# A change to a kernel

A Trainium2 kernel in Tile. Each change is traced through the code before it is run; then its result is given, and at the end why.

## The inputs

From the reference program:

~~~python
kernel_name = 'mk_gnn_resnorm_d1_gnn_r8_859a8e'
_drawn_inputs = setup_inputs
def setup_inputs(seed: int=0):
    np.random.seed(seed)
    _w = jnp.asarray
    def _rec_inputs():
        import jax
        import jax.numpy as jnp
        _gk = jax.random.key(seed)
        x = -0.0003713 + 1 * jax.random.normal(jax.random.fold_in(_gk, 1), (12500, 128), jnp.float32)
        src = jax.random.randint(jax.random.fold_in(_gk, 2), (200000,), 0, 12500, jnp.int32)
        dst = jax.random.randint(jax.random.fold_in(_gk, 3), (200000,), 0, 12500, jnp.int32)
        _o = jnp.argsort(dst, stable=True)
        src = src[_o]
        dst = dst[_o]
        edge_type_8 = jax.random.randint(jax.random.fold_in(_gk, 12), (200000,), 0, 8, jnp.int32)
        return (x, src, dst, edge_type_8)
    x, src, dst, edge_type_8 = _rec_inputs()
    def _L0_gnn_setup():
        import jax, jax.numpy as jnp
        import numpy as np
        N_NODES = 12500
        N_EDGES = 200000
        HIDDEN = 128
        N_REL = 8
        N_BASES = 8
        N_LAYERS = 2
        def _rgcn_conv(x, src, dst, et, basis, comp, root, bias):
            W = jnp.einsum('rb,bio->rio', comp, basis)
            xw = jnp.einsum('ni,rio->nro', x, W)
            msgs = xw[src, et]
            seg = dst * N_REL + et
            summed = jax.ops.segment_sum(msgs, seg, num_segments=N_NODES * N_REL)
            cnt = jax.ops.segment_sum(jnp.ones((msgs.shape[0],), x.dtype), seg, num_segments=N_NODES * N_REL)
            mean = summed / jnp.maximum(cnt, 1.0)[:, None]
            agg = mean.reshape(N_NODES, N_REL, HIDDEN).sum(axis=1)
            return agg + x @ root + bias
        key = jax.random.key(seed)
        ks = jax.random.split(key, 8)
        x = jax.random.normal(ks[0], (N_NODES, HIDDEN), dtype=jnp.float32)
        edge_index = jax.random.randint(ks[1], (2, N_EDGES), 0, N_NODES, dtype=jnp.int64)
        edge_type = jax.random.randint(ks[2], (N_EDGES,), 0, N_REL, dtype=jnp.int64)
        s = 1.0 / np.sqrt(HIDDEN)
        basis = jax.random.normal(ks[3], (N_LAYERS, N_BASES, HIDDEN, HIDDEN), dtype=jnp.float32) * s
        comp = jax.random.normal(ks[4], (N_LAYERS, N_REL, N_BASES), dtype=jnp.float32) * (1.0 / np.sqrt(N_BASES))
        root = jax.random.normal(ks[5], (N_LAYERS, HIDDEN, HIDDEN), dtype=jnp.float32) * s
        bias = jnp.zeros((N_LAYERS, HIDDEN), dtype=jnp.float32)
        return {'x': x, 'edge_index': edge_index, 'edge_type': edge_type, 'basis': basis, 'comp': comp, 'root': root, 'bias': bias}
    _L0_gnn_all = _L0_gnn_setup()
    _L0_gnn_in = {k: v for k, v in _L0_gnn_all.items() if k in ('basis', 'comp', 'root', 'bias')}
    del _L0_gnn_all
    return {'x': x, 'src': src, 'dst': dst, 'edge_type_8': edge_type_8, 'L0_gnn_basis': _L0_gnn_in['basis'], 'L0_gnn_comp': _L0_gnn_in['comp'], 'L0_gnn_root': _L0_gnn_in['root'], 'L0_gnn_bias': _L0_gnn_in['bias']}
def setup_inputs(seed=0):
    import zlib
    import numpy as np
    out = dict(_drawn_inputs(seed))
    spreads = {'L0_gnn_bias': (0.0, 0.1)}
    factors = {}
    for name, (base, spread) in spreads.items():
        noise = np.random.default_rng([zlib.crc32(name.encode()), seed]).standard_normal(out[name].shape)
        drawn = base * np.exp(spread * noise) if base else spread * noise
        out[name] = jnp.asarray(drawn.astype(out[name].dtype))
    for name, factor in factors.items():
        out[name] = (out[name] * factor).astype(out[name].dtype)
    return out
~~~

## The kernel

This version passes the check below. Parts that the changes do not touch are left out, as marked.

~~~python
from contextlib import ExitStack
import concourse.bass as bass
import concourse.tile as tile
from concourse import mybir
from concourse.masks import make_identity
from concourse._compat import with_exitstack
F32 = mybir.dt.float32
F16 = mybir.dt.float16
I32 = mybir.dt.int32
AF = mybir.ActivationFunctionType
ALU = mybir.AluOpType
AX = mybir.AxisListType
PSUM = bass.MemoryType.PSUM
DRAM = bass.MemoryType.DRAM
# ... lines 15 to 28 left out
):
    nc = tc.nc
    P = 128
    N, D = x.shape
    E = src.shape[0]
    L, NB = basis.shape[0], basis.shape[1]
    R = comp.shape[1]
    NT = (N + P - 1) // P
    G = 4
    NACC = 2
    T = -(-E // (P * G)) * G
    NG = T // G
# ... lines 41 to 45 left out
    const = ctx.enter_context(tc.tile_pool(name="g_const", bufs=1))
    dram = ctx.enter_context(tc.tile_pool(name="g_dram", bufs=1, space=DRAM))
    src_i = const.tile([P, T], I32, name="src_i")
    key_f = const.tile([P, T], F32, name="key_f")
# ... lines 50 to 52 left out
    with tc.tile_pool(name="g_edges", bufs=1) as ep:
# ... lines 54 to 65 left out
        nc.vector.scalar_tensor_tensor(key_f, fa, float(R), etf, op0=ALU.mult, op1=ALU.add)
# ... lines 67 to 72 left out
        nc.vector.scalar_tensor_tensor(hk_f, fb, float(R), etf, op0=ALU.mult, op1=ALU.add)
    ident = const.tile([P, P], F32, name="ident")
# ... lines 75 to 88 left out
    eps = const.tile([P, 1], F32, name="eps")
# ... lines 90 to 99 left out
    w_sb = const.tile([P, L, R + 1, D], F32, name="w_sb")
    bias_sb = const.tile([P, L, D], F32, name="bias_sb")
# ... lines 102 to 105 left out
    def weights():
        with tc.tile_pool(name="g_wload", bufs=1) as wp:
# ... lines 108 to 112 left out
            for l in range(L):
                b_sb = wp.tile([P, NB, D], F32, name="b_sb")
# ... lines 115 to 124 left out
        NF = N // P
        half = NF // 2
# ... lines 127 to 130 left out
    def edges(l, table, cnt):
        AHEAD = 3
        with ExitStack() as es:
            gp = es.enter_context(tc.tile_pool(name=f"g_gp{l}", bufs=AHEAD + 2))
            wk = es.enter_context(tc.tile_pool(name=f"g_wk{l}", bufs=2))
# ... lines 136 to 147 left out
            for g in range(NG):
# ... lines 149 to 153 left out
                same = wk.tile([P, G, P], F32, name="same", bufs=3)
                nc.vector.tensor_tensor(same, pk, key_f[:, ts].unsqueeze(2).to_broadcast([P, G, P]),
                                        op=ALU.is_equal)
                if l == 0:
# ... lines 158 to 171 left out
                    half = NT * R // 2
# ... lines 173 to 194 left out
    def nodes(l, h_sb):
        last = l == L - 1
        with ExitStack() as es:
            sp = es.enter_context(tc.tile_pool(name=f"g_sp{l}", bufs=2))
            wk = es.enter_context(tc.tile_pool(name=f"g_nw{l}", bufs=2))
            pt_p = es.enter_context(tc.tile_pool(name=f"g_pt{l}", bufs=2, space=PSUM))
            po_p = es.enter_context(tc.tile_pool(name=f"g_po{l}", bufs=2, space=PSUM))
            for nt in range(NT):
# ... lines 203 to 215 left out
                for r0 in range(0, R + 1, 4):
                    r1 = min(r0 + 4, R + 1)
                    pt = pt_p.tile([P, 4, P], F32, name=f"pt{r0}", bufs=2)
# ... lines 219 to 226 left out
                po = po_p.tile([P, D], F32, name="po")
# ... lines 228 to 239 left out
                st = wk.tile([P, nc.vector.BN_STATS_DIM], F32, name="st")
# ... lines 241 to 249 left out
    with tc.tile_pool(name="g_cntp", bufs=1, space=PSUM) as cp:
        cnt = cp.tile([P, 2, 512], F32, name="cnt")
        with tc.tile_pool(name="g_zp", bufs=1) as zp:
# ... lines 253 to 258 left out
        half = NT * R // 2
# ... lines 260 to 265 left out
class Plan:
    def __init__(self, tc, lanes):
# ... lines 268 to 271 left out
        for kind, n in lanes.items():
            for i in range(n):
                self.sems[kind, i] = tc.alloc_semaphore(f"s_{kind}{i}")
# ... lines 275 to 280 left out
    def add(self, eng, emit, reads=(), writes=(), lane=None, n=1):
        raw, war = {}, {}
        writes = list(writes) + [c for c in reads if c[0] in self.banks]
        def need(d, op):
            proc, at = self.ops[op][0:2]
# ... lines 286 to 314 left out
        for d, exact in ((raw, True), (war, False)):
            for p, at in d.items():
                if known.get(p, 0) >= at or waits.get(p, 0) >= at:
                    continue
                if p in self.signals and not exact:
                    later = [a for a in self.signals[p] if a >= at]
                    at = min(later) if later else at
                waits[p] = max(at, waits.get(p, 0))
# ... lines 323 to 327 left out
        for p, at in waits.items():
# ... lines 329 to 334 left out
        at = self.count[proc]
# ... lines 336 to 338 left out
        self.ops.append((proc, at, eng, emit, waits))
    seen = None
    last = None
    banks = ("ps", "py", "po", "pt", "ct")
    def emit(self):
        value = {e: {a: i + 1 for i, a in enumerate(sorted(s))} for e, s in self.signals.items()}
        for proc, at, eng, emit, waits in self.ops:
            for p, a in sorted(waits.items(), key=str):
                self.engines[eng].wait_ge(self.sems[p], value[p][a] if p in value else a)
            ins = emit()
            if proc != eng:
                for x in ins if isinstance(ins, list) else [ins]:
                    x.then_inc(self.sems[proc], 16)
            elif at in value[eng]:
                ins.then_inc(self.sems[eng], 1)
        for p in self.last:
            self.engines["SP"].wait_ge(self.sems[p], self.count[p])
# ... lines 356 to 362 stand in the diff
        return self.tiles[i], (self.name, i)
@with_exitstack
def ordered_path(
    ctx: ExitStack,
    tc: tile.TileContext,
    bad: bass.AP,
    x: bass.AP,
    src: bass.AP,
    dst: bass.AP,
    et: bass.AP,
    basis: bass.AP,
    comp: bass.AP,
    root: bass.AP,
    bias: bass.AP,
    out: bass.AP,
):
    nc = tc.nc
    P = 128
    N, D = x.shape
    E = src.shape[0]
    L, NB = basis.shape[0], basis.shape[1]
    R = comp.shape[1]
    NT = (N + P - 1) // P
    K = P // R
    T = -(-E // P)
    LAST = E - (T - 1) * P
    B = -(-T // P)
    BF = T // P
    TL = T - BF * P
    Q = 4
    NQ = -(-T // Q)
    G = 8
    NG = -(-T // G)
    GB = P // G
    HALO = 48
    C = P + 2 * HALO
# ... lines 399 to 412 stand in the diff
    kr = keep([P, B * P], F32, "kr")
    w = keep([P, B * P], F32, "w")
# ... lines 415 to 422 stand in the diff
    id_h = keep([P, P], F16, "id_h")
# ... lines 424 to 434 stand in the diff
    small = {n: keep([P, 1], t, n) for n, t in (
        ("nb_i", I32), ("nb_n", F32), ("p_in", I32), ("p_inf", F32), ("p_g", I32), ("p_gf", F32),
# ... lines 437 to 468 stand in the diff
    lsp = keep([P, 2], F32, "lsp")
    own = keep([P, B, GB], F32, "own")
    off = keep([P, B], F32, "off")
    o2 = keep([P, B], F32, "o2")
    nb_f = keep([1, 1], F32, "nb_f")
    plan = Plan(tc, {"hw": 8, "aq": 4, "gq": 3})
    plan.seen, plan.last = {}, {}
    def vec(emit, reads=(), writes=()):
        plan.add("DVE", emit, reads, writes)
    def act(emit, reads=(), writes=()):
        plan.add("ACT", emit, reads, writes)
    def pe(emit, reads=(), writes=()):
        plan.add("PE", emit, reads, writes)
    def pool(emit, reads=(), writes=()):
        plan.add("POOL", emit, reads, writes)
    def load(out_t, in_t, reads=(), writes=(), q="SP"):
        e = nc.sync if q == "SP" else nc.scalar
        plan.add(q, lambda: e.dma_start(out_t, in_t), reads, writes, lane="hw" if q == "SP" else "aq")
    def copy(out_t, in_t, reads, writes):
        act(lambda: nc.scalar.activation(out_t, in_t, AF.Copy), reads, writes)
    rows_g = {}
    def gather(l, q):
        if q >= NQ:
            return
        t, cell = rows_r.take()
        rows_g[l, q] = (t, cell)
        ids = idx if l == 0 else idy
        def emit():
            return [nc.gpsimd.indirect_dma_start(
                out=t[:, i - q * Q, :], out_offset=None, in_=x if l == 0 else y_d,
                in_offset=bass.IndirectOffsetOnAxis(ap=ids[:, i:i + 1], axis=0))
                for i in range(q * Q, min((q + 1) * Q, T))]
# ... lines 501 to 507 stand in the diff
        def emit0():
            return nc.vector.tensor_scalar(w_sb[:, l, r, :], b_sb[:, l, 0, :], comp_sb[:, c0:c0 + 1], None,
                                           op0=ALU.mult)
        vec(emit0, [("b_sb", l), "comp"], [("w", l, r)])
        for b in range(1, NB):
            vec(lambda b=b: nc.vector.scalar_tensor_tensor(
                w_sb[:, l, r, :], b_sb[:, l, b, :], comp_sb[:, c0 + b:c0 + b + 1], w_sb[:, l, r, :],
                op0=ALU.mult, op1=ALU.add), [], [("w", l, r)])
    def rows(a, t0, n, c0, c1):
        return bass.AP(tensor=a.tensor, offset=a.offset + t0 * P + c0, ap=[[P, n], [1, c1 - c0]])
    def blocks(a, b0, b1, c0, c1):
        return bass.AP(tensor=a.tensor, offset=a.offset + b0 * P * P + c0,
                       ap=[[P, P], [P * P, b1 - b0], [1, c1 - c0]])
# ... lines 521 to 531 left out
    def start():
# ... lines 533 to 542 left out
        vec(lambda: nc.vector.memset(src_i[:, BF, :], 0), [], [("pad", "src")])
        vec(lambda: nc.vector.memset(ex[:, BF, :], R), [], [("pad", "ex")])
        vec(lambda: nc.vector.tensor_scalar(ident, jmp, 0.0, None, op0=ALU.is_equal), ["jmp"], ["ident"])
        for q, a, t, nm in (("ACT", dst, dx, "dx"), ("SP", et, ex, "ex")):
            load(t[0:1, 0, HALO:], rows(a, 0, 1, 0, P + HALO), [], [(nm, 0, 1)], q)
            load(t[1:113, 0, :], rows(a, 1, 112, -HALO, P + HALO), [], [(nm, 0, 2)], q)
            load(t[113:P, 0, :], rows(a, 113, P - 113, -HALO, P + HALO), [], [(nm, 0, 3)], q)
        load(src_i[:, 1:BF, :], blocks(src, 1, BF, 0, P), [], [("src", b) for b in range(1, BF)])
        load(src_i[:TL - 1, BF, :], rows(src, BF * P, TL - 1, 0, P), [("pad", "src")], [("src", BF)])
        load(src_i[TL - 1:TL, BF, :LAST], rows(src, T - 1, 1, 0, LAST), [("pad", "src")], [("src", BF, 1)])
        load(comp_sb, bass.AP(tensor=comp.tensor, offset=comp.offset, ap=[[0, P], [1, L * R * NB]]), [],
             ["comp"], "ACT")
        load(b_sb[:, 0], basis[0].rearrange("b i o -> i b o"), [], [("b_sb", 0)])
# ... lines 556 to 563 stand in the diff
    def turned(by, dst_t, name, src_t, src_c, b0, b1, skip=0):
        pt, pc = pt_b
        nb = b1 - b0
        def emit():
            for b in range(nb):
                last = nc.tensor.transpose(pt[:, b, :], src_t[:, b, :], ident)
            return last
        pe(emit, [src_c, "ident"], [pc])
        o = dst_t[:, b0 * P + skip:b1 * P]
        i = pt[:, :nb, :].rearrange("p b t -> p (b t)")[:, skip:]
        cells = [(name, b) for b in range(b0, b1)]
# ... lines 575 to 580 left out
        vec(lambda: nc.vector.tensor_copy(t[:, :b1 - b0, :], src_i[:, b0:b1, :]), ends("src", b0, b1), [c])
        turned("DVE", idx, "idx", t, c, b0, b1, Q if b0 == 0 else 0)
    def counts(i):
# ... lines 584 to 586 left out
        dxc = ends("dx", b0, b1) + ([("dx", 0, n) for n in (1, 2, 3)] if b0 == 0 else [])
# ... lines 588 to 592 left out
        vec(lambda: nc.vector.tensor_single_scalar(low[:, :nb], dx[:, bs], 255, op=ALU.bitwise_and), dxc, ["low"])
# ... lines 594 to 596 left out
        for s0 in range(1, HALO, S4):
            ss = range(s0, min(s0 + S4, HALO))
            eq, ec = eqs.take()
# ... lines 600 to 603 left out
            def emit(ss=ss, eq=eq, s0=s0):
                for s in ss:
                    nc.tensor.matmul(ct[:, :nb, :], id_h, eq[:, s - s0, :nb, main], start=(s == 1), stop=False)
                    last = nc.tensor.matmul(ct[:, :nb, :], id_h, eq[:, s - s0, :nb, HALO - s:HALO + P - s],
                                            start=False, stop=(s == HALO - 1))
                return last
            pe(emit, [ec + (s - s0,) for s in ss] + ["id_h"], [cc])
            yield
        rel, rc = turns.take()
# ... lines 613 to 635 left out
        pt, pc = pt_b
        def emit():
            for b in range(nb):
                last = nc.tensor.transpose(pt[:, b, :], nr[:, b, :], ident)
            return last
# ... lines 641 to 644 left out
    def where():
        dxc = ends("dx", 0, B) + [("dx", 0, n) for n in (1, 2, 3)] + [("pad", "dx")]
# ... lines 647 to 658 left out
        pt, pc = pt_b
        pf = pt.rearrange("p b t -> p (b t)")[:, :B * GB]
        pe(lambda: nc.tensor.matmul(pf, sel.rearrange("p g k -> p (g k)"), spread.rearrange("p b g -> p (b g)"),
                                    start=True, stop=True), ["sel", "spread"], [pc])
        for b in range(B):
            vec(lambda b=b: nc.vector.tensor_scalar(base[:, b], iota_f[:, :GB].rearrange("p (a c) -> p a c", c=2),
                                                    64.0, float(b * P * GB // 2 - P), op0=ALU.mult, op1=ALU.add),
                ["iota"], [("base", b)])
        bc = [("base", b) for b in range(B)]
        vec(lambda: nc.vector.tensor_scalar(base[:, :, :, 1], base[:, :, :, 1], 64.0, None, op0=ALU.add), bc, ["base"])
        vec(lambda: nc.vector.tensor_tensor(pos.rearrange("p b g -> p (b g)"), pf,
                                            base.rearrange("p b a c -> p (b a c)"), op=ALU.subtract),
            [pc, "base"] + bc, ["pos"])
# ... lines 672 to 687 stand in the diff
        dxc = ends("dx", 0, B) + [("dx", 0, n) for n in (1, 2, 3)] + [("pad", "dx")]
        for emit, r, wr in (
            (lambda: nc.vector.tensor_copy(part_f, part), ["part"], "part_f"),
            (lambda: nc.vector.memset(real, 1.0), [], "real"),
            (lambda: nc.vector.tensor_scalar(real[:, BF:B], part_f, float(TL - 1), None, op0=ALU.is_lt),
             ["part_f"], "real"),
            (lambda: nc.vector.tensor_tensor(span, dx[:, :, HALO + P - 1], dx[:, :, HALO], op=ALU.subtract),
             dxc, "span"),
            (lambda: nc.vector.tensor_scalar(span, span, float(K - 1), None, op0=ALU.is_gt), [], "span"),
            (lambda: nc.vector.tensor_tensor(span, span, real, op=ALU.mult), ["real"], "span"),
            (lambda: nc.vector.tensor_reduce(fails[:, B:B + 1], span, axis=AX.X, op=ALU.max), ["span"], ("fails", B)),
            (lambda: nc.vector.tensor_tensor(lsp[:, 0:1], dx[:, BF, HALO + LAST - 1:HALO + LAST],
# ... lines 700 to 707 left out
    def check_place():
        for emit, r, wr in (
            (lambda: nc.vector.tensor_scalar(real[:, BF:B], part_f, float(TL), None, op0=ALU.is_lt),
             ["part_f"], "real"),
            (lambda: nc.vector.tensor_tensor(own, base.rearrange("p b a c -> p b (a c)"),
                                             mine[:, None, :].to_broadcast([P, B, GB]), op=ALU.mult),
             ["base", "mine"], "own"),
# ... lines 715 to 722 left out
        ):
            vec(emit, r, [wr])
    def check_all():
        pt, pc = pt_b
        pb = pt.rearrange("p b t -> p (b t)")
        pe(lambda: nc.tensor.matmul(pb[0:1, :B + 3], ones, fails, start=True, stop=True),
           ["ones"] + [("fails", b) for b in range(B + 3)], [pc])
        vec(lambda: nc.vector.tensor_reduce(nb_f, pb[0:1, :B + 3], axis=AX.X, op=ALU.max), [pc], ["nb_f"])
        vec(lambda: nc.vector.tensor_copy(bad, nb_f), ["nb_f"], ["bad"])
    def rows_of(j):
        return min(P, N - j * P)
    def tiles_of(g):
# ... lines 735 to 741 stand in the diff
        t, cell = dm_r.take()
        dms[l, q] = (t, cell)
        wide, ids = (P, kr) if l == 0 else (2 * P, near)
        def emit():
            for i in range(q * Q, q * Q + in_quad(q)):
                last = nc.vector.tensor_scalar(t[:, i - q * Q, :wide], cols[:, :wide], ids[:, i:i + 1],
                                               w[:, i:i + 1], op0=ALU.is_equal, op1=ALU.mult)
# ... lines 749 to 776 stand in the diff
        s, sc = s_b[q % 2]
        def emit():
            for i in range(in_quad(q)):
                last = nc.tensor.matmul(s[:, i, :], t[:, i, :], d[:, i, :P], start=True, stop=True)
            return last
        pe(emit, [c, dc], [sc])
        g = q * Q // G
        if g not in sT:
            sT[g] = sT_r.take()
        o, oc = sT[g]
        k0 = q * Q - g * G
# ... lines 788 to 795 stand in the diff
        t, c = sT.pop(g)
        y, yc = y_b
        def emit():
            for r in range(R):
                last = nc.tensor.matmul(y[:m], t[:, r, :nt, :].rearrange("p t k -> p (t k)"), w_sb[:, 0, r, :],
                                        start=(r == 0), stop=(r == R - 1))
            return last
        pe(emit, [c + (0,), c + (1,)] + [("w", 0, r) for r in range(R)], [yc])
        o, oc = ys[g] = ys_r.take()
        copy(o[:m], y[:m], [yc], [oc])
    def place_in(g):
        m = tiles_of(g) * K
        t, c = pl[g] = pl_r.take()
        vec(lambda: nc.vector.tensor_scalar(t[:m], cols[:m], pos[:m, g // (2 * R), g % (2 * R):g % (2 * R) + 1],
                                            None, op0=ALU.is_equal), ["cols", "pos"], [c])
    def place(g):
# ... lines 812 to 863 stand in the diff
        a, ac = acc[k]
        n = in_quad(q)
# ... lines 866 to 916 stand in the diff
        for _ in range(n):
            if next(gen, gen) is gen:
                return True
        return False
    start()
    sources(0, 1)
    vec(lambda: nc.vector.tensor_copy(id_h, ident), ["ident"], ["id_h"])
    vec(lambda: nc.vector.memset(eps, 1e-5), [], ["eps"])
    vec(lambda: nc.vector.memset(ones, 1.0), [], ["ones"])
    vec(lambda: nc.vector.tensor_single_scalar(small["nb_i"], part, G, op=ALU.add), ["part"], ["nb_i"])
    vec(lambda: nc.vector.tensor_single_scalar(small["nb_i"], small["nb_i"], 4, op=ALU.logical_shift_right), [], ["nb_i"])
    vec(lambda: nc.vector.tensor_copy(small["nb_n"], small["nb_i"]), ["nb_i"], ["nb_n"])
    vec(lambda: nc.vector.tensor_scalar(small["nb_n"], small["nb_n"], float(P), float(-P), op0=ALU.mult, op1=ALU.add),
        [], ["nb_n"])
# ... lines 931 to 941 stand in the diff
        weight(0, r)
    def prep():
        for i in range(1, len(groups)):
            if i + 1 < len(groups):
                sources(*groups[i + 1])
                yield
            yield from counts(i)
    parts = prep()
# ... lines 950 to 956 stand in the diff
        if q == 1:
            where()
        if q % 2 == 0 and g > 0:
            place_in(g - 1)
# ... lines 961 to 977 stand in the diff
            weight(1, q)
        if parts is not None:
            if run(parts, 2):
                parts = None
# ... lines 982 to 1021 stand in the diff
def kernel_body(
    ctx: ExitStack,
    tc: tile.TileContext,
    x: bass.AP,
    src: bass.AP,
    dst: bass.AP,
    et: bass.AP,
    basis: bass.AP,
    comp: bass.AP,
    root: bass.AP,
    bias: bass.AP,
    out: bass.AP,
# ... lines 1034 to 1043 left out
def kernel(**inputs):
# ... lines 1045 to 1051 left out
    for name in _INS:
        a = _np.ascontiguousarray(inputs[name])
        arrays[f"in_{name}_dram"] = a
        args.append(nc.dram_tensor(f"in_{name}_dram", a.shape, _mybir.dt.from_np(a.dtype), kind="ExternalInput").ap())
    for i, (shape, dtype) in enumerate(_OUTS):
        dt = _mybir.dt.from_np(_np.dtype(dtype))
        args.append(nc.dram_tensor(f"out_{i}_dram", shape, dt, kind="ExternalOutput").ap())
# ... lines 1059 to 1063 left out
~~~

## The check

Each version is built for the chip and then run in the instruction-level simulator with its race detector on. The run must end, and the outputs must be finite and agree with the reference within bounds. A version can fail by a data race, a semaphore race, a deadlock, NaN or inf, wrong values, a read of memory that it has not written, or a refusal by the build. The simulator fills memory that was never written with NaN and refuses most reads of bytes that still belong to an earlier tile. Tile gives a tile its slot at its first write; tiles of one tag take their slots in the order in which the code first writes them, while other ready work may be reordered; a deadlock over slots is found when the kernel is built.

## Change 1, to the kernel above

~~~diff
--- before.py
+++ after.py
@@ -356,7 +356,7 @@
 class Ring:
     def __init__(self, pool, n, shape, dtype, name):
         self.name, self.at = name, 0
-        self.tiles = [pool.tile(shape, dtype, name=f"{name}{i}") for i in range(n)]
+        self.tiles = n if pool is None else [pool.tile(shape, dtype, name=f"{name}{i}") for i in range(n)]
     def take(self):
         i = self.at
         self.at = (i + 1) % len(self.tiles)
@@ -399,14 +399,17 @@
     S4 = 4
     AHEAD = 12
     H = R // 2
-    assert D == P and R * K == P and B == BF + 1 and 1 < TL and LAST < P and BF % 4 == 0
+    S = 8
+    GN = P * S
+    NX = -(-N // GN)
+    HA = 8
+    assert D == P and R * K == P and B == BF + 1 and 1 < TL and LAST < P and BF % 4 == 0 and NQ % 2 == 1 and N % 2 == 0
     main = slice(HALO, HALO + P)
     const = ctx.enter_context(tc.tile_pool(name="const", bufs=1))
     dram = ctx.enter_context(tc.tile_pool(name="dram", bufs=1, space=DRAM))
     psum = ctx.enter_context(tc.tile_pool(name="psum", bufs=1, space=PSUM))
     def keep(shape, dtype, name):
         return const.tile(shape, dtype, name=name)
-    hT_d = dram.tile([NT * P, P], F32, name="hT_d")
     y_d = dram.tile([N * R, D], F32, name="y_d")
     idx = keep([P, B * P], I32, "idx")
     idy = keep([P, B * P], I32, "idy")
@@ -415,8 +418,7 @@
     near = keep([P, B * P], F32, "near")
     pos = keep([P, B, 2 * R], F32, "pos")
     w_sb = keep([P, L, R + 1, D], F32, "w_sb")
-    bias_sb = keep([P, D], F32, "bias_sb")
-    bias_t = keep([P, 1], F32, "bias_t")
+    bias_t = keep([P, L], F32, "bias_t")
     eps = keep([P, 1], F32, "eps")
     ones = keep([P, 1], F32, "ones")
     ident = keep([P, P], F32, "ident")
@@ -424,11 +426,35 @@
     jmp = keep([P, P], I32, "jmp")
     iota_f = keep([P, 2 * P], F32, "iota_f")
     part = keep([P, 1], I32, "part")
-    dx = keep([P, B, C], I32, "dx")
-    ex = keep([P, B, C], I32, "ex")
-    src_i = keep([P, B, P], I32, "src_i")
+    over = {}
+    at = HA * P
+    def early(n, dtype, name, cells):
+        nonlocal at
+        over[name] = (at, at + n, cells)
+        at += n
+        return lambda arena: arena[:, over[name][0]:over[name][1]].bitcast(dtype)
+    b_f = early(L * NB * D, F32, "b_sb", [("b_sb", l) for l in range(L)])
+    eq_f = [early(S4 * 4 * C // 2, F16, f"eq{i}", [("eq", i, s) for s in range(S4)]) for i in range(2)]
+    low_f = early(4 * C, I32, "low", ["low"])
+    key_f = early(4 * C // 2, F16, "key", ["key"])
+    src_f = early(B * P, I32, "src_i", [("src", b) for b in range(B)] + [("src", BF, 1), ("pad", "src")])
+    tu_f = [early(4 * P, F32, f"tu{i}", [("tu", i)] + [("tu", i, b) for b in range(4)]) for i in range(3)]
+    dx_f = early(B * C, I32, "dx", [("dx", b) for b in range(B)] + [("dx", 0, n) for n in (1, 2, 3)]
+                 + [("dx", BF, 1), ("pad", "dx")])
+    ex_f = early(B * C, I32, "ex", [("ex", b) for b in range(B)] + [("ex", 0, n) for n in (1, 2, 3)]
+                 + [("ex", BF, 1), ("pad", "ex")])
+    arena = keep([P, max(at, NT * P)], F32, "arena")
+    hT = arena[:, :NT * P]
+    dx, ex = (f(arena).rearrange("p (b c) -> p b c", b=B) for f in (dx_f, ex_f))
+    src_i = src_f(arena).rearrange("p (b c) -> p b c", b=B)
+    b_sb = b_f(arena).rearrange("p (l b d) -> p l b d", l=L, b=NB)
+    key = key_f(arena).rearrange("p (b c) -> p b c", b=4)
+    low = low_f(arena).rearrange("p (b c) -> p b c", b=4)
+    turns = Ring(None, [f(arena).rearrange("p (b c) -> p b c", b=4) for f in tu_f], None, None, "tu")
+    eqs = Ring(None, [f(arena).rearrange("p (s b c) -> p s b c", s=S4, b=4) for f in eq_f], None, None, "eq")
+    def h_cells(j):
+        return [("h", j)] + [c for a, b, cells in over.values() if a < (j + 1) * P and b > j * P for c in cells]
     comp_sb = keep([P, L * R * NB], F32, "comp_sb")
-    b_sb = keep([P, L, NB, D], F32, "b_sb")
     first = keep([P, B], F32, "first")
     mine = keep([P, GB], F32, "mine")
     base = keep([P, B, GB // 2, 2], F32, "base")
@@ -437,32 +463,24 @@
         ("p_r", I32), ("p_rf", F32))}
     sel = keep([P, G, K], F32, "sel")
     spread = keep([P, B, GB], F32, "spread")
-    key = keep([P, 4, C], F16, "key")
-    low = keep([P, 4, C], I32, "low")
-    eqs = Ring(const, 2, [P, S4, 4, C], F16, "eq")
-    turns = Ring(const, 3, [P, 4, P], F32, "tu")
     rows_r = Ring(const, AHEAD + 2, [P, Q, D], F32, "rows")
     dm_r = Ring(const, 4, [P, Q, 2 * P], F32, "dm")
     sT_r = Ring(const, 3, [P, R, G, K], F32, "sT")
     pl_r = Ring(const, 3, [P, 2 * P], F32, "pl")
     ys_r = Ring(const, 3, [P, D], F32, "ys")
-    hin_r = Ring(const, 5, [P, D], F32, "h_in")
-    hT_r = Ring(const, 3, [P, P], F32, "hT")
-    h_r = Ring(const, 3, [P, D], F32, "h")
-    yc_r = Ring(const, 3, [P, P], F32, "y_col")
+    carry_r = Ring(const, 3, [P, P], F32, "carry")
+    v_r = Ring(const, 3, [P, P], F32, "v")
     yr_r = Ring(const, 2, [P, R, D], F32, "y_row")
-    xs_r = Ring(const, 4, [P, D], F32, "xs")
-    st_r = Ring(const, 3, [P, nc.vector.BN_STATS_DIM + nc.vector.BN_AGGR_DIM + 1], F32, "st")
+    xg_r = Ring(const, 2, [P, S, D], F32, "x_g")
+    wide_r = Ring(const, 2, [P, GN], F32, "wide")
+    st_r = Ring(const, 2, [P, 4, nc.vector.BN_STATS_DIM + nc.vector.BN_AGGR_DIM + 1], F32, "st")
     cols = psum.tile([P, 2 * P], F32, name="cols")
     s_b = [(psum.tile([P, Q, P], F32, name=f"s{i}"), ("ps", i)) for i in range(2)]
     y_b = (psum.tile([P, D], F32, name="y"), ("py", 0))
-    po_b = [(psum.tile([P, D], F32, name=f"po{i}"), ("po", i)) for i in range(2)]
+    po_b = [(psum.tile([P, 4, P], F32, name=f"po{i}"), ("po", i)) for i in range(2)]
     pt_b = (psum.tile([P, 4, P], F32, name="pt"), ("pt", 0))
     ct_b = (psum.tile([P, 4, P], F32, name="ct"), ("ct", 0))
     fails = keep([P, B + 3], F32, "fails")
-    v1 = keep([P, P], F32, "v1")
-    v2 = keep([P, P], F32, "v2")
-    v3 = keep([P, P], F32, "v3")
     real = keep([P, B], F32, "real")
     part_f = keep([P, 1], F32, "part_f")
     span = keep([P, B], F32, "span")
@@ -501,7 +519,7 @@
         b = q * Q // P
         reads = ["idx0" if l == 0 and q == 0 else ("idx", b)] if l == 0 else [("idy", b)]
         if l == 1 and q == 0:
-            reads += [("y_d", j) for j in range(NT)]
+            reads += [("y_d", j) for j in range(NT - 2)] + [("y_d", j, k) for j in (NT - 2, NT - 1) for k in (0, 1)]
         plan.add("POOL", emit, reads, [cell], lane="gq", n=min(Q, T - q * Q))
     def weight(l, r):
         c0 = (l * R + r) * NB
@@ -556,8 +574,9 @@
         load_ends(*groups[1])
         for l in range(L):
             load(w_sb[:, l, R, :], root[l], [], [("w", l, R)], "ACT")
-        load(bias_sb, bass.AP(tensor=bias.tensor, offset=bias.offset, ap=[[0, P], [1, D]]), [], ["bias"], "ACT")
-        load(bias_t, bass.AP(tensor=bias.tensor, offset=bias.offset + D, ap=[[1, P], [1, 1]]), [], ["bias_t"], "ACT")
+        for l in range(L):
+            load(bias_t[:, l:l + 1], bass.AP(tensor=bias.tensor, offset=bias.offset + l * D, ap=[[1, P], [1, 1]]), [],
+                 [("bias_t", l)], "ACT")
         load(b_sb[:, 1], basis[1].rearrange("b i o -> i b o"), [], [("b_sb", 1)])
         for g in groups[2:]:
             load_ends(*g)
@@ -672,16 +691,19 @@
         vec(lambda: nc.vector.tensor_scalar(pos, pos, small["p_rf"], None, op0=ALU.add), ["p_rf"], ["pos"])
     def check_edges(b):
         dxc = [("dx", b), ("dx", b, 1), ("dx", b, 2), ("dx", b, 3), ("pad", "dx")]
+        t, tc_ = turns.take()
+        v1, v2, v3 = (t[:, i, :] for i in range(3))
+        c1, c2, c3 = tc_, tc_ + (1,), tc_ + (2,)
         for emit, r, wr in (
             (lambda: nc.vector.tensor_tensor(v1, dx[:, b, HALO + 1:HALO + P + 1], dx[:, b, main], op=ALU.is_lt),
-             dxc, "v1"),
+             dxc, c1),
             (lambda: nc.vector.tensor_tensor(v2, dx[:, b, 2 * HALO:2 * HALO + P], dx[:, b, main], op=ALU.subtract),
-             dxc, "v2"),
-            (lambda: nc.vector.tensor_scalar(v3, v2, 250.0, None, op0=ALU.is_gt), ["v2"], "v3"),
-            (lambda: nc.vector.tensor_tensor(v1, v1, v3, op=ALU.max), ["v3"], "v1"),
-            (lambda: nc.vector.tensor_scalar(v3, v2, 1.0, None, op0=ALU.is_lt), ["v2"], "v3"),
-            (lambda: nc.vector.tensor_tensor(v1, v1, v3, op=ALU.max), ["v3"], "v1"),
-            (lambda: nc.vector.tensor_reduce(fails[:, b:b + 1], v1, axis=AX.X, op=ALU.max), ["v1"], ("fails", b)),
+             dxc, c2),
+            (lambda: nc.vector.tensor_scalar(v3, v2, 250.0, None, op0=ALU.is_gt), [c2], c3),
+            (lambda: nc.vector.tensor_tensor(v1, v1, v3, op=ALU.max), [c3], c1),
+            (lambda: nc.vector.tensor_scalar(v3, v2, 1.0, None, op0=ALU.is_lt), [c2], c3),
+            (lambda: nc.vector.tensor_tensor(v1, v1, v3, op=ALU.max), [c3], c1),
+            (lambda: nc.vector.tensor_reduce(fails[:, b:b + 1], v1, axis=AX.X, op=ALU.max), [c1], ("fails", b)),
         ):
             vec(emit, r, [wr])
     def check_span():
@@ -735,7 +757,8 @@
         return min(G, T - g * G)
     def in_quad(q):
         return min(Q, T - q * Q)
-    dms, h_in, hT, po, sT, ys, pl = {}, {}, {}, {}, {}, {}, {}
+    dms, sT, ys, pl = {}, {}, {}, {}
+    acc, carry, xs, xT, wide = {}, {}, {}, {}, {}
     def onehot(l, q):
         if q >= NQ:
             return
@@ -749,28 +772,41 @@
             return last
         b = q * Q // P
         vec(emit, ["cols", ("kr" if l == 0 else "near", b), ("wt", b)], [cell])
-    def load_block(j):
-        if j >= NT:
+    def shape_of(n):
+        m = min(GN, N - n * GN)
+        return (P, S) if m == GN else (m // 2, 2)
+    def in_rows(a, n):
+        p, k = shape_of(n)
+        return a[n * GN:n * GN + p * k, :].rearrange("(p s) d -> p (s d)", s=k)
+    def load_x(n):
+        if n >= NX:
             return
+        p, k = shape_of(n)
+        t, c = xs[n] = xg_r.take()
+        load(t[:p, :k, :].rearrange("p s d -> p (s d)"), in_rows(x, n), [], [c])
+    def by_slot(t, n):
+        p, k = shape_of(n)
+        return t[:, :p * k].rearrange("f (p s) -> f s p", s=k)
+    def turn_x(n, h):
+        p, k = shape_of(n)
+        t, c = xs[n]
+        if h == 0:
+            xT[n] = wide_r.take()
+        o, oc = xT[n]
+        pt, pc = pt_b
+        m = min(4, k)
+        def emit():
+            for s in range(m):
+                last = nc.tensor.transpose(pt[:, s, :p], t[:p, 4 * h + s, :], ident[:p, :p])
+            return last
+        pe(emit, [c, "ident"], [pc])
+        copy(by_slot(o, n)[:, 4 * h:4 * h + m, :], pt[:, :m, :p], [pc], [oc + (h,)])
+    def x_cols(j):
         n = rows_of(j)
-        t, c = h_in[j] = hin_r.take()
-        load(t[:n], x[j * P:j * P + n, :], [], [c])
-    def turn_block(j):
-        n = rows_of(j)
-        t, c = h_in[j]
-        o, oc = hT[j] = hT_r.take()
-        pt, pc = pt_b
-        pe(lambda: nc.tensor.transpose(pt[:, 0, :n], t[:n, :], ident[:n, :n]), [c, "ident"], [pc])
-        copy(o[:, :n], pt[:, 0, :n], [pc], [oc])
-    def open_block(j):
-        n = rows_of(j)
-        t, c = hT.pop(j)
-        p, pc = po[j] = po_b[j % 2]
-        pe(lambda: nc.tensor.matmul(p[:n], t[:, :n], w_sb[:, 0, R, :], start=True, stop=False),
-           [c, ("w", 0, R)], [pc])
-    def pair(g):
-        j0 = g // 2 - 1 + g % 2
-        return [(c, j0 + c) for c in range(2) if 0 <= j0 + c < NT]
+        o, oc = xT[j * P // GN]
+        return o[:, j * P % GN:j * P % GN + n], [oc + (0,), oc + (1,)]
+    def two_blocks(g):
+        return (g + 1) // 2 - 1
     def means(q):
         t, c = rows_g.pop((0, q))
         d, dc = dms.pop((0, q))
@@ -788,8 +824,6 @@
         n = in_quad(q)
         copy(o[:, :, k0:k0 + n, :].rearrange("p r t k -> p t r k"),
              s[:, :n, :].rearrange("p t (r k) -> p t r k", k=K), [sc], [oc + (q % 2,)])
-    def fresh(g):
-        return [j for _, j in pair(g) if j not in po]
     def product(g):
         nt = tiles_of(g)
         m = nt * K
@@ -812,52 +846,78 @@
         m = tiles_of(g) * K
         t, c = pl.pop(g)
         o, oc = ys.pop(g)
-        closed = [j for _, j in pair(g) if g == min(2 * j + 2, NG - 1)]
+        k = two_blocks(g)
+        opens = g == 0 or two_blocks(g - 1) != k
+        last = g == NG - 1 or two_blocks(g + 1) != k
+        if opens:
+            b, bc = po_b[k % 2]
+            acc[k] = b.rearrange("p t d -> p (t d)")[:, :2 * P], bc
+        a, ac = acc[k]
+        root_in = opens and k >= 0
+        reads = [c, oc]
+        if root_in:
+            xt, xc = x_cols(k)
+            reads += xc + [("w", 0, R)]
         def emit():
-            for k, j in pair(g):
-                n = rows_of(j)
-                last = nc.tensor.matmul(po[j][0][:n], t[:m, k * P:k * P + n], o[:m], start=False,
-                                        stop=(j in closed))
-            return last
-        pe(emit, [c, oc], [po[j][1] for _, j in pair(g)])
-        return closed
-    def close_block(j):
+            ins = nc.tensor.matmul(a, o[:m], t[:m], start=opens, stop=last and not root_in)
+            if root_in:
+                ins = nc.tensor.matmul(a[:, :rows_of(k)], w_sb[:, 0, R, :], xt, start=False, stop=last)
+            return ins
+        pe(emit, reads, [ac])
+        if last:
+            n = finish(0, k)
+            if n is not None:
+                table(k)
+    def finish(l, k):
+        a, ac = acc.pop(k)
+        if k + 1 < NT:
+            nt, ncell = carry[k + 1] = carry_r.take()
+            act(lambda: nc.scalar.activation(nt, a[:, P:], AF.Identity, bias=bias_t[:, l:l + 1]),
+                [ac, ("bias_t", l)], [ncell])
+        if k < 0:
+            return None
+        n = rows_of(k)
+        v, vc = v_r.take()
+        t, c = carry.pop(k)
+        h = hT[:, k * P:k * P + n]
+        if l == 0:
+            res, rc = x_cols(k)
+            o, oc = h, h_cells(k)
+        else:
+            res, rc = h, [("h", k)]
+            g = k * P // GN
+            if g not in wide:
+                wide[g] = wide_r.take()
+            o, oc = wide[g][0][:, k * P % GN:k * P % GN + n], [wide[g][1] + (k,)]
+        vec(lambda: nc.vector.tensor_add(v[:, :n], a[:, :n], t[:, :n]), [ac, c], [vc])
+        vec(lambda: nc.vector.scalar_tensor_tensor(o, v[:, :n], 0.0, res, op0=ALU.max, op1=ALU.add),
+            [vc] + rc, oc)
+        return n
+    def table(j):
         n = rows_of(j)
-        p, pc = po[j]
-        t, c = h_in.pop(j)
-        h, hc = h_r.take()
-        vec(lambda: nc.vector.tensor_add(h[:n], p[:n], bias_sb[:n]), [pc, "bias"], [hc])
-        vec(lambda: nc.vector.scalar_tensor_tensor(h[:n], h[:n], 0.0, t[:n], op0=ALU.max, op1=ALU.add), [c], [hc])
-        pt, pc2 = pt_b
-        yc, ycc = yc_r.take()
         yr, yrc = yr_r.take()
-        def turn():
-            pe(lambda: nc.tensor.transpose(pt[:, 0, :n], h[:n, :], ident[:n, :n]), [hc, "ident"], [pc2])
-            copy(yc[:, :n], pt[:, 0, :n], [pc2], [ycc])
-            load(hT_d[j * P:(j + 1) * P, :n], yc[:, :n], [ycc], [("hT_d", j)])
+        split = j >= NT - 2
         def half(k):
-            pe(lambda: nc.tensor.matmul(pt[:n].rearrange("p r d -> p (r d)"), yc[:, :n],
+            hb, bc = ct_b if split and k == 1 else pt_b
+            pe(lambda: nc.tensor.matmul(hb[:n].rearrange("p r d -> p (r d)"), hT[:, j * P:j * P + n],
                                         w_sb[:, 1, k * H:(k + 1) * H, :].rearrange("p r d -> p (r d)"),
                                         start=True, stop=True),
-               [ycc] + [("w", 1, r) for r in range(k * H, (k + 1) * H)], [pc2])
-            copy(yr[:n, k * H:(k + 1) * H, :], pt[:n], [pc2], [yrc + (k,)])
-            if k == 1:
+               [("h", j)] + [("w", 1, r) for r in range(k * H, (k + 1) * H)], [bc])
+            if split and k == 1:
+                vec(lambda: nc.vector.tensor_copy(yr[:n, H:, :], hb[:n]), [bc], [yrc + (k,)])
+            else:
+                copy(yr[:n, k * H:(k + 1) * H, :], hb[:n], [bc], [yrc + (k,)])
+            if split:
+                load(y_d[j * P * R:(j * P + n) * R, :].rearrange("(p r) d -> p r d", r=R)[:, k * H:(k + 1) * H, :],
+                     yr[:n, k * H:(k + 1) * H, :], [yrc + (k,)], [("y_d", j, k)])
+            elif k == 1:
                 load(y_d[j * P * R:(j * P + n) * R, :].rearrange("(p r) d -> p (r d)", r=R),
                      yr[:n].rearrange("p r d -> p (r d)"), [yrc + (0,), yrc + (1,)], [("y_d", j)])
-        todo.extend([turn, lambda: half(0), lambda: half(1)])
+        todo.extend([lambda: half(0), lambda: half(1)])
     todo = []
-    acc, carry, hTs, xs, vs = {}, {}, {}, {}, {}
     acc_b = [(s_b[0][0].rearrange("p t d -> p (t d)")[:, :2 * P], s_b[0][1]),
              (s_b[1][0].rearrange("p t d -> p (t d)")[:, :2 * P], s_b[1][1]),
              (ct_b[0].rearrange("p t d -> p (t d)")[:, :2 * P], ct_b[1])]
-    def load2(k):
-        if not 0 <= k < NT:
-            return
-        n = rows_of(k)
-        t, c = hTs[k] = hin_r.take()
-        load(t[:, :n], hT_d[k * P:(k + 1) * P, :n], [("hT_d", k)], [c])
-        t, c = xs[k] = xs_r.take()
-        load(t[:n], x[k * P:k * P + n, :], [], [c])
     def add_rows(q, k, opens, last):
         t, c = rows_g.pop((1, q))
         d, dc = dms.pop((1, q))
@@ -866,51 +926,51 @@
         root_in = opens and k >= 0
         reads = [c, dc]
         if root_in:
-            ht, hc = hTs[k]
+            ht, hc = hT[:, k * P:k * P + rows_of(k)], ("h", k)
             reads += [hc, ("w", 1, R)]
         def emit():
             for i in range(n):
                 ins = nc.tensor.matmul(a, t[:, i, :], d[:, i, :], start=(opens and i == 0),
                                        stop=(last and i == n - 1))
                 if i == 0 and root_in:
-                    nc.tensor.matmul(a[:, :rows_of(k)], w_sb[:, 1, R, :], ht[:, :rows_of(k)], start=False, stop=False)
+                    nc.tensor.matmul(a[:, :rows_of(k)], w_sb[:, 1, R, :], ht, start=False, stop=False)
             return ins
         pe(emit, reads, [ac])
-    def finish(k):
-        a, ac = acc.pop(k)
-        if k + 1 < NT:
-            nt, ncell = carry[k + 1] = hT_r.take()
-            act(lambda: nc.scalar.activation(nt, a[:, P:], AF.Identity, bias=bias_t), [ac, "bias_t"], [ncell])
-        if k < 0:
-            return
-        n = rows_of(k)
-        v, vc = vs[k] = yc_r.take()
-        t, c = carry.pop(k)
-        ht, hc = hTs.pop(k)
-        vec(lambda: nc.vector.tensor_add(v[:, :n], a[:, :n], t[:, :n]), [ac, c], [vc])
-        vec(lambda: nc.vector.scalar_tensor_tensor(v[:, :n], v[:, :n], 0.0, ht[:, :n], op0=ALU.max, op1=ALU.add),
-            [hc], [vc])
-    def norm(k):
-        if k < 0:
-            return
-        n = rows_of(k)
-        v, vc = vs.pop(k)
-        xt, xc = xs.pop(k)
-        p, pc = po_b[k % 2]
-        h, hc = h_r.take()
+    def norm(n, h):
+        p, k = shape_of(n)
+        m = min(4, k)
+        vt, vc = wide[n]
+        xt, xc = xs[n]
+        b, bc = po_b[h]
         st, sc = st_r.take()
-        o, oc = ys_r.take()
-        S, A = nc.vector.BN_STATS_DIM, nc.vector.BN_AGGR_DIM
-        pe(lambda: nc.tensor.transpose(p[:n, :], v[:, :n], ident), [vc, "ident"], [pc])
-        vec(lambda: nc.vector.tensor_add(h[:n], p[:n, :], xt[:n]), [pc, xc], [hc])
-        vec(lambda: nc.vector.bn_stats(st[:n, :S], h[:n]), [hc], [sc])
-        vec(lambda: nc.vector.bn_aggr(st[:n, S:S + A], st[:n, :S]), [], [sc])
-        act(lambda: nc.scalar.activation(st[:n, S + A:], st[:n, S + 1:S + 2], AF.Sqrt, bias=eps[:n]),
-            [sc, "eps"], [sc + (1,)])
-        vec(lambda: nc.vector.reciprocal(st[:n, S + A:], st[:n, S + A:]), [], [sc + (1,)])
-        vec(lambda: nc.vector.tensor_scalar(o[:n], h[:n], st[:n, S:S + 1], st[:n, S + A:], op0=ALU.subtract,
-                                            op1=ALU.mult), [hc, sc, sc + (1,)], [oc])
-        load(out[k * P:k * P + n, :], o[:n], [oc], [("out", k)])
+        z = xt[:p, 4 * h:4 * h + m, :]
+        zc = xc + (h,)
+        A, M = nc.vector.BN_STATS_DIM, nc.vector.BN_AGGR_DIM
+        def emit():
+            for s in range(m):
+                last = nc.tensor.transpose(b[:p, s, :], by_slot(vt, n)[:, 4 * h + s, :], ident)
+            return last
+        def add():
+            blocks_in = range(n * S, min(n * S + S, NT))
+            pe(emit, [vc + (j,) for j in blocks_in] + ["ident"], [bc])
+            vec(lambda: nc.vector.tensor_add(z, b[:p, :m, :], z), [bc, xc], [zc])
+        def stats():
+            for s in range(m):
+                vec(lambda s=s: nc.vector.bn_stats(st[:p, s, :A], z[:, s, :]), [zc], [sc + (s,)])
+            for s in range(m):
+                vec(lambda s=s: nc.vector.bn_aggr(st[:p, s, A:A + M], st[:p, s, :A]), [sc + (s,)], [sc + (s, 1)])
+            act(lambda: nc.scalar.activation(st[:p, :m, A + M], st[:p, :m, A + 1], AF.Sqrt, bias=eps[:p]),
+                [sc + (s, 1) for s in range(m)] + ["eps"], [sc + (9,)])
+        def scale():
+            vec(lambda: nc.vector.reciprocal(st[:p, :m, A + M], st[:p, :m, A + M]), [], [sc + (9,)])
+            for s in range(m):
+                vec(lambda s=s: nc.vector.tensor_scalar(z[:, s, :], z[:, s, :], st[:p, s, A:A + 1],
+                                                        st[:p, s, A + M:], op0=ALU.subtract, op1=ALU.mult),
+                    [sc + (9,), sc + (s, 1)], [zc] if s == m - 1 else [])
+        def store():
+            load(in_rows(out, n), xt[:p, :k, :].rearrange("p s d -> p (s d)"), [xc + (i,) for i in range(h + 1)],
+                 [("out", n), xc])
+        todo.extend([add, stats, scale] + ([store] if h == (k - 1) // 4 else []))
     def sup(q):
         return (q * Q + G) // (2 * G) - 1
     def run(gen, n):
@@ -931,11 +991,12 @@
     copy(cols, iota_f, ["iota"], ["cols"])
     for q in range(AHEAD):
         gather(0, q)
-    load_block(0)
-    load_block(1)
+    load_x(0)
     run(counts(0), 99)
     sources(*groups[1])
-    turn_block(0)
+    for h in range(S // 4):
+        turn_x(0, h)
+    load_x(1)
     for q in range(2):
         onehot(0, q)
     for r in range(R):
@@ -950,7 +1011,7 @@
     later = [lambda b=b: check_edges(b) for b in range(B)]
     later += [check_span, check_place, check_all]
     later.reverse()
-    for q in range(NQ):
+    for q in range(NQ - 1):
         g = q * Q // G
         gather(0, q + AHEAD)
         onehot(0, q + 2)
@@ -961,17 +1022,13 @@
         means(q)
         if q % 2 == 0:
             if g > 0:
-                for j in fresh(g - 1):
-                    open_block(j)
                 product(g - 1)
-        else:
-            if g > 0:
-                for j in place(g - 1):
-                    close_block(j)
-            for j in fresh(g):
-                if j not in hT:
-                    turn_block(j)
-                load_block(j + 1)
+        elif g > 0:
+            place(g - 1)
+            k, n = two_blocks(g - 1), two_blocks(g - 1) // S + 1
+            if k % S == S // 2 and g % 2 == 1 and n < NX:
+                todo.extend([lambda n=n, h=h: turn_x(n, h) for h in range(-(-shape_of(n)[1] // 4))])
+                todo.append(lambda n=n: load_x(n + 1))
         if q % 4 != 3 and todo:
             todo.pop(0)()
         if q < R:
@@ -982,40 +1039,48 @@
         elif later:
             later.pop()()
     g = NG - 1
-    for j in place(g - 1):
-        close_block(j)
-    product(g)
-    place_in(g)
     while todo:
         todo.pop(0)()
-    for j in place(g):
-        close_block(j)
+    place_in(g - 1)
+    product(g - 1)
+    place_in(g)
+    means(NQ - 1)
+    place(g - 1)
+    todo.pop(0)()
+    product(g)
+    todo.pop(0)()
+    place(g)
     while todo:
         todo.pop(0)()
     for q in range(AHEAD):
         gather(1, q)
-    load2(0)
+    for n in range(2):
+        load_x(n)
     for q in range(2):
         onehot(1, q)
-    due = []
     for q in range(NQ):
         k = sup(q)
         gather(1, q + AHEAD)
+        if q + AHEAD == NQ - 1:
+            pool(lambda: nc.gpsimd.drain())
         onehot(1, q + 2)
         opens = q == 0 or sup(q - 1) != k
         last = q == NQ - 1 or sup(q + 1) != k
         if opens:
             acc[k] = acc_b[k % 3]
-            load2(k + 1)
         add_rows(q, k, opens, last)
-        for d in due:
-            norm(d)
-        due = []
+        if todo:
+            todo.pop(0)()
         if last:
-            finish(k)
-            due.append(k)
-    for d in due:
-        norm(d)
+            finish(1, k)
+            n = k // S
+            if k >= 0 and (k % S == S - 1 or k == NT - 1):
+                for h in range(-(-shape_of(n)[1] // 4)):
+                    norm(n, h)
+                if n + 2 < NX:
+                    todo.append(lambda n=n: load_x(n + 2))
+    while todo:
+        todo.pop(0)()
     with tc.tile_critical():
         plan.emit()
 @with_exitstack
~~~

### Trace

1. Diff in order.
 - `Ring`: accepts ready-made views.
 - Constants: S=8, GN=1024, NX=13, HA=8, and a longer assert. `hT_d`, `bias_sb`, `src_i`, `b_sb`, `v1`..`v3` and some rings go.
 - `arena`: one F32 tile holding hT and, overlapped, `b_sb`, eq, low, key, `src_i`, tu, dx, ex.
 - New rings carry(3), v(3), x_g(2), wide(2), st(2). The `po` banks become [P,4,P].
 - Layer-1 gather reads split `y_d` cells. `bias_t` is [P,L].
 - `check_edges` uses the tu ring.
 - `load_x`/`turn_x`/`x_cols` replace block loads.
 - `place` accumulates transposed. `finish`, `table` and `norm` are rewritten.
 - Loop: last quad peeled, a Pool drain added, work queued in `todo`.

2. Sizes. N=12500 gives NT=98 with 84 rows last; T=1563, B=13, BF=12, TL=27, NQ=391 (odd), NG=196, K=16, C=224. The assert holds. The last x group has 212 rows, shape (106,2).

3. Arena offsets in words: b_sb 1024–3072, eq 3072–6656, low to 7552, key to 8000, src to 9664, tu to 11200, dx to 14112, ex to 17024. The F16 views: 1792 words give 3584 halves = 4·4·224, and 448 give 896 = 4·224. Both match their rearranges.

4. SBUF space. Five [P,1664] tiles 33280; pos 832; w_sb 9216; ident, id_h, jmp, iota 2304; arena 68096; comp 512; base, spread, own 2496; mine and sel 576. That is 117312. Rings: rows 28672, dm 16384, sT 12288, pl 3072, ys, carry and v 4608, yr, x_g and wide 24576, reaching 206912. Small tiles at 32-byte padding add about 1184, giving about 208096. The Trainium skill's SBUF page gives about 208 KiB usable (212992), so about 4.9 KB remain. PSUM: cols, s×2, y, po×2, pt, ct make eight banks.

5. Does h overwrite early data still wanted? `o, oc = h, h_cells(k)` puts every overlapped listed cell in the writes. Block 8 reaches `b_sb`; `weight(1, q)` runs at q<8, while block 8 finishes near q=39. The unlisted `b_sb` reads for b≥1 are on DVE, as is the h write; PE waits for the weights they make before the `table` matmuls of the first blocks, and DVE waits for later PE results in `finish` before block 8's h write. Block 24 reaches eq near q=103; counts take about 45 yields or somewhat more at two per q. Some `("dx", b, 1)` cells that `check_edges` names are absent from `over`, but no load writes those.

6. `check_edges` temporaries: v1 writes `tc_`, v2 and v3 sub-cells. A former whole-tile PE read of `tc_` is met by v1's wait, first on DVE. If counts record PE reads under `tc_+(0,)`, v1 would not name that one. Those lines are left out; the checks start only after `parts` ends. This remains an unseen spot, not a shown fault.

7. Window algebra. `two_blocks`: g=0→-1, 1→0, 2→0, 3→1, 195→97. `base` gives g=0: -128, g=1: 0, g=2: 0, g=3: 128, so the 256 one-hot columns are blocks k and k+1. Matmul of `o[:m]` against `t[:m]` gives [D,256], one bank. `start=opens` comes first, then root with `start=False` accumulates on set bits. `stop` is right for window -1 (g=0 alone) and 97 (g=195 alone). `finish` makes carry[k+1] = upper half + bias, and block k adds lower half + carry[k]; block 0 gets it from window -1, so bias enters once.

8. x columns. Row p·8+s of a group lies in t[p,s]; `by_slot` writes column p·8+s, so `x_cols(j)` is a contiguous run. For n=12, p=106, k=2, m=2: 212 columns; blocks 96 and 97 use 0–127 and 128–211. It reads cell 1, which this group did not write, but no bytes depend on it.

9. Are turns queued in time? At k=4 (g=11, q=23) `turn_x(1)` is appended; block 8's root is needed in `place(17)` at q=37. Three pops per four quads against two table entries per block drain it. For n=12: queued at q=375, needed at q=385, seven pops between. Closed. Slot reuse of `wide` in layer 0 is covered because every reader names both cells.

10. Tail. The loop stops at q=389 with place(193). Then place_in(194), product(194), means(390), place(194) → finish 96, table(96) adds two entries. One pop, product(195), another pop, place(195) → 97. `onehot(0, 390)` was made at q=388 and its gather long before. Both unguarded pops find an entry.

11. `y_d`: blocks 96 and 97 write cells (j,0) and (j,1), others (j); `gather` for l=1, q=0 reads exactly these. Later gathers follow it on Pool. The second half uses `ct` through DVE; acc_b[2], also `ct`, is first used for k=-1, ordered by the ("ct",0) bank cell.

12. Is layer-1 `wide` reuse ordered? `finish` writes cell (slot,k), while the PE transposes of the group two earlier read (slot,k-16): different names, so no WAR is recorded. Group 0 is queued at k=7; its `add` entries pop within seven quads, and each `vec` waits on `bc`, thus on those transposes. Block 16's write is a later DVE instruction. The order follows through DVE. At the layer change, `x_cols` readers on PE precede the accumulator results that DVE awaited in `finish(0,97)`.

13. `norm`. Out rows p, slots m, bank po[h]; z = PSUM + SBUF, one PSUM input. Statistics are per slot; Sqrt on ACT writes (9); reciprocal waits for it, then the scale names (9) and (s,1). Only the last scale names `zc`, sufficient in FIFO order. `store` reads each half and writes `xc`, so `load_x(n+2)` waits for the store to complete. norm(12) finds `xs[12]`, since group 10's queue drained long before k=97. n=12 makes one half, then stores.

14. Drain on Pool at q=378 follows the last gather; it has no reads or writes, and nothing printed waits on it. The `wide` inside `onehot` is local and leaves the dict alone.

15. Forecast: no printed line yields a certain fault. The riskiest access is the DVE write into a reused `wide` slot under a fresh cell name; it is closed by `[bc, xc]` in `add`. What remains open is the omitted counts cells and the 4.9 KB margin. A pass is expected.

Verdict before the run: it passes the check (chance of passing: 77 in 100).

### Result

The version passed the check. It also gave the right result on a Trainium2 chip.

## Why change 1 passed

A near version deadlocked:

~~~text
DeadlockException: Deadlock detected!
Tile v1_148 (needed by I-76632, InstNoOp from kernel.py::1084) is waiting for a slot of tag 'v1' (without tag= or offset=, a tile's tag is its name) of pool 'const' (bufs=1); all of that tag's slots are held by v1_129.
Tile v2_149 (needed by I-76632, InstNoOp from kernel.py::1084) is waiting for a slot of tag 'v2' (without tag= or offset=, a tile's tag is its name) of pool 'const' (bufs=1); all of that tag's slots are held by v2_130.
If the tiles on a line above must be live at the same time, raise bufs= for their tag or give some of them another tag.
  line 1124, in kernel: with _tile.TileContext(nc) as tc:
~~~

From that version to this one (the hunks that bear on the fault; one other is left out):

~~~diff
--- before.py
+++ after.py
@@ -482,7 +482,4 @@
     ct_b = (psum.tile([P, 4, P], F32, name="ct"), ("ct", 0))
     fails = keep([P, B + 3], F32, "fails")
-    v1 = keep([P, P], F32, "v1")
-    v2 = keep([P, P], F32, "v2")
-    v3 = keep([P, P], F32, "v3")
     real = keep([P, B], F32, "real")
     part_f = keep([P, 1], F32, "part_f")
@@ -695,14 +692,17 @@
     def check_edges(b):
         dxc = [("dx", b), ("dx", b, 1), ("dx", b, 2), ("dx", b, 3), ("pad", "dx")]
+        t, tc_ = turns.take()
+        v1, v2, v3 = (t[:, i, :] for i in range(3))
+        c1, c2, c3 = tc_, tc_ + (1,), tc_ + (2,)
         for emit, r, wr in (
             (lambda: nc.vector.tensor_tensor(v1, dx[:, b, HALO + 1:HALO + P + 1], dx[:, b, main], op=ALU.is_lt),
-             dxc, "v1"),
+             dxc, c1),
             (lambda: nc.vector.tensor_tensor(v2, dx[:, b, 2 * HALO:2 * HALO + P], dx[:, b, main], op=ALU.subtract),
-             dxc, "v2"),
-            (lambda: nc.vector.tensor_scalar(v3, v2, 250.0, None, op0=ALU.is_gt), ["v2"], "v3"),
-            (lambda: nc.vector.tensor_tensor(v1, v1, v3, op=ALU.max), ["v3"], "v1"),
-            (lambda: nc.vector.tensor_scalar(v3, v2, 1.0, None, op0=ALU.is_lt), ["v2"], "v3"),
-            (lambda: nc.vector.tensor_tensor(v1, v1, v3, op=ALU.max), ["v3"], "v1"),
-            (lambda: nc.vector.tensor_reduce(fails[:, b:b + 1], v1, axis=AX.X, op=ALU.max), ["v1"], ("fails", b)),
+             dxc, c2),
+            (lambda: nc.vector.tensor_scalar(v3, v2, 250.0, None, op0=ALU.is_gt), [c2], c3),
+            (lambda: nc.vector.tensor_tensor(v1, v1, v3, op=ALU.max), [c3], c1),
+            (lambda: nc.vector.tensor_scalar(v3, v2, 1.0, None, op0=ALU.is_lt), [c2], c3),
+            (lambda: nc.vector.tensor_tensor(v1, v1, v3, op=ALU.max), [c3], c1),
+            (lambda: nc.vector.tensor_reduce(fails[:, b:b + 1], v1, axis=AX.X, op=ALU.max), [c1], ("fails", b)),
         ):
             vec(emit, r, [wr])
~~~

The easiest break is a tile name. `v_r = Ring(const, 3, [P, P], F32, "v")` makes tiles named v0, v1 and v2 through `name=f"{name}{i}"`. The near version also kept `keep([P, P], F32, "v1")`, "v2" and "v3" in the same pool `const`, which has `bufs=1`.

The message states the rule: a tile's tag is its name, and one tag shares its slots. It names tags v1 and v2 and not v3, exactly the overlap of the two sets. Its numbers fit too: counting `tile` calls from v1_129 in the ring, through y_row, x_g, wide, st, the eight PSUM tiles and `fails`, gives 148 for the kept v1 and 149 for v2.

One instruction, I-76632, needs the kept tiles while the ring's tiles still hold the slots. Likely this is the `tc.tile_critical()` block, which contains all uses of both. No order frees a slot, so the build stops and no program reaches a chip.

This version drops the three `keep` calls and takes `v1, v2, v3 = (t[:, i, :] for i in range(3))` from `turns`, so those names are Python views, not tiles. The kernel before the change had the kept tiles but no ring called "v".

The trace in hindsight. The forecast was right, but the deciding risk was not examined. Step 1 lists that `v1`..`v3` go and that a `v(3)` ring arrives, yet no step compares tile names; step 15 calls the reused `wide` slot riskiest.

Step 9 is false in "needed at q=385": block 96 opens at g=193, and `place(193)` runs at q=389, as step 10 itself says. Nine pops precede it after q=375, not seven; the closure stands.

Step 6 rests on left-out counts lines, and step 5's "about 45 yields" partly on left-out group bounds. The clean run settles step 6's doubt for the simulator, and the build settles the space margin.

To carry over. When a change adds a ring that numbers its tile names, compare the generated names with every other name in that pool: in a pool with `bufs=1` like `const`, two tiles of one name, without `tag=`, `offset=` or a `bufs=` of their own, that must live together deadlock the build.
